# Batch loop of a hand-synchronised adaLN transformer block moved from Python unrolling to per-engine hardware loops

A Trainium2 kernel in raw Bass, reviewed for correctness before it was run.

## The reference

~~~python
import numpy as np
import jax
import jax.numpy as jnp
def _softmax(x, axis=-1):
    return jax.nn.softmax(x, axis=axis)
def _gelu(x):
    return jax.nn.gelu(x, approximate=True)
def _silu(x):
    return jax.nn.silu(x)
def _sigmoid(x):
    return jax.nn.sigmoid(x)
def _layernorm(x, axis=-1, eps=1e-05):
    m = jnp.mean(x, axis=axis, keepdims=True)
    v = jnp.var(x, axis=axis, keepdims=True)
    return (x - m) / jnp.sqrt(v + eps)
def _scatter_add(tgt, idx, src, axis=0):
    return tgt.at[idx].add(src)
def _segment_sum(src, seg, n):
    return jax.ops.segment_sum(src, seg, n)
kernel_name = 'mk_adaln_d1_jaxref_r4_82917f'
def setup_inputs(seed: int=0):
    np.random.seed(seed)
    _w = jnp.asarray
    def _L0_attn_setup():
        import jax, jax.numpy as jnp
        import numpy as np
        B, S, DIN, DIM = (1, 1024, 256, 256)
        NH, NKV = (16, 4)
        HD = DIM // NH
        GS = NH // NKV
        key = jax.random.key(seed)
        ks = jax.random.split(key, 5)
        def w(k, shape, fan_in):
            return jax.random.normal(k, shape, jnp.float32) * fan_in ** (-0.5)
        return {'x': jax.random.normal(ks[0], (B, S, DIN), jnp.float32), 'wq': w(ks[1], (DIM, DIN), DIN), 'wk': w(ks[2], (NKV * HD, DIN), DIN), 'wv': w(ks[3], (NKV * HD, DIN), DIN), 'wo': w(ks[4], (DIM, DIM), DIM)}
    _L0_attn_in = _L0_attn_setup()
    def _L0_ffn_setup():
        import jax, jax.numpy as jnp
        import numpy as np
        HIDDEN = 256
        INTER = 1024
        key = jax.random.key(seed)
        k1, k2, k3, k4, k5 = jax.random.split(key, 5)
        hidden_states = jax.random.normal(k1, (4, 512, HIDDEN), dtype=jnp.float32)
        W1 = jax.random.normal(k2, (HIDDEN, INTER), dtype=jnp.float32) * (1.0 / np.sqrt(HIDDEN))
        b1 = jax.random.normal(k3, (INTER,), dtype=jnp.float32) * 0.02
        W2 = jax.random.normal(k4, (INTER, HIDDEN), dtype=jnp.float32) * (1.0 / np.sqrt(INTER))
        b2 = jax.random.normal(k5, (HIDDEN,), dtype=jnp.float32) * 0.02
        return {'hidden_states': hidden_states, 'W1': W1, 'b1': b1, 'W2': W2, 'b2': b2}
    _L0_ffn_in = _L0_ffn_setup()
    _L0_c = _w((lambda *s: np.random.randn(*s).astype(np.float32) * 0.05)(2, 256))
    _L0_wmod = _w((lambda *s: np.random.randn(*s).astype(np.float32) * 0.05)(256, 6 * 256) * 256 ** (-0.5))
    _d = {'L0_attn_x': _L0_attn_in['x'], 'L0_attn_wq': _L0_attn_in['wq'], 'L0_attn_wk': _L0_attn_in['wk'], 'L0_attn_wv': _L0_attn_in['wv'], 'L0_attn_wo': _L0_attn_in['wo'], 'L0_ffn_W1': _L0_ffn_in['W1'], 'L0_ffn_b1': _L0_ffn_in['b1'], 'L0_ffn_W2': _L0_ffn_in['W2'], 'L0_ffn_b2': _L0_ffn_in['b2'], 'L0_c': _L0_c, 'L0_wmod': _L0_wmod}
    _x0 = _d['L0_attn_x']
    _d['L0_attn_x'] = jax.random.normal(jax.random.fold_in(jax.random.key(seed), 1), (2, 2048, 256), dtype=_x0.dtype)
    del _x0
    return _d
def reference(L0_attn_x, L0_attn_wq, L0_attn_wk, L0_attn_wv, L0_attn_wo, L0_ffn_W1, L0_ffn_b1, L0_ffn_W2, L0_ffn_b2, L0_c, L0_wmod):
    def _L0_attn_ref(x, wq, wk, wv, wo):
        import jax, jax.numpy as jnp
        import numpy as np
        B, S, DIN, DIM = (1, 1024, 256, 256)
        NH, NKV = (16, 4)
        HD = DIM // NH
        GS = NH // NKV
        b, s, _ = x.shape
        q = (x @ wq.T).reshape(b, s, NKV, GS, HD)
        k = (x @ wk.T).reshape(b, s, NKV, HD)
        v = (x @ wv.T).reshape(b, s, NKV, HD)
        scale = jnp.asarray(HD ** 0.5, x.dtype)
        att = jnp.einsum('bsgmd,btgd->bgmst', q, k) / scale
        causal = jnp.triu(jnp.ones((s, s), bool), 1)
        att = jnp.where(causal, -jnp.inf, att)
        att = jax.nn.softmax(att, axis=-1)
        ctx = jnp.einsum('bgmst,btgd->bsgmd', att, v).reshape(b, s, DIM)
        return ctx @ wo.T
    def _L0_ffn_ref(hidden_states, W1, b1, W2, b2):
        import jax, jax.numpy as jnp
        import numpy as np
        HIDDEN = 256
        INTER = 1024
        h = jax.nn.relu(jnp.einsum('bsh,hi->bsi', hidden_states, W1) + b1)
        return jnp.einsum('bsi,ih->bsh', h, W2) + b2
    x = L0_attn_x
    mod = (_silu(L0_c) @ L0_wmod).reshape(L0_c.shape[0], 6, 1, -1)
    sa, ca, ga, sb, cb, gb = (mod[:, 0], mod[:, 1], mod[:, 2], mod[:, 3], mod[:, 4], mod[:, 5])
    ga = (2 * (ga >= 0) - 1) * jnp.maximum(jnp.abs(ga), 0.25)
    gb = (2 * (gb >= 0) - 1) * jnp.maximum(jnp.abs(gb), 0.25)
    h = _layernorm(x, axis=-1) * (1 + ca) + sa
    x = x + ga * _L0_attn_ref(h, L0_attn_wq, L0_attn_wk, L0_attn_wv, L0_attn_wo)
    h = _layernorm(x, axis=-1) * (1 + cb) + sb
    x = x + gb * _L0_ffn_ref(h, L0_ffn_W1, L0_ffn_b1, L0_ffn_W2, L0_ffn_b2)
    return x
_drawn_inputs = setup_inputs
def setup_inputs(seed=0):
    import zlib
    import numpy as np
    out = dict(_drawn_inputs(seed))
    spreads = {}
    factors = {'L0_ffn_b1': 8.0, 'L0_ffn_b2': 8.0}
    for name, (base, spread) in spreads.items():
        noise = np.random.default_rng([zlib.crc32(name.encode()), seed]).standard_normal(out[name].shape)
        drawn = base * np.exp(spread * noise) if base else spread * noise
        out[name] = jnp.asarray(drawn.astype(out[name].dtype))
    for name, factor in factors.items():
        out[name] = (out[name] * factor).astype(out[name].dtype)
    return out
~~~

## The kernel before

This version passed the check below.

~~~python
from contextlib import ExitStack
import numpy as np
import concourse.bass as bass
from concourse import mybir
F32 = mybir.dt.float32
BF16 = mybir.dt.bfloat16
ACT = mybir.ActivationFunctionType
ALU = mybir.AluOpType
AX_X = mybir.AxisListType.X
B, S, D = 2, 2048, 256
HEADS, GROUPS, HD = 16, 4, 16
GH = HEADS // GROUPS
INTER = 1024
EPS = 1e-5
SCALE = float(HD) ** -0.5
P = 128
CHUNK = 512
CT = CHUNK // P
CHUNKS = S // CHUNK
TILES = S // P
DH = D // P
MT = INTER // P
HALF_HEADS = HEADS // DH
Q_PARTS = (0, 0, 0, 1, 1, 2)
K_PARTS = (0, 1, 2, 0, 1, 0)
ROWS = len(Q_PARTS) * HD
SHIFT_ROWS = ROWS + 2
VW = 32
CREDIT = 2
NEG = -3.0e38
BANKS = 8
MISC = 7
SCORE_BANKS = (0, 1, 2, 3)
MAX_BANKS = (4, 5)
OUT_BANK = 6
def make_plan():
    def maxima(c, g):
        return [("max", c, g, m, i, k) for m in range(GH) for i in range(CT) for k in range(c + 1)]
    def project(c):
        first = [("fill", "xT", c, n) for n in range(DH)]
        return first, [("fill", "q", c, n) for n in range(DH)] + [("fill", "kv", c, 0), ("fill", "v", c, 0)]
    def feed(c):
        wo = [("fill", "ctxT", c, n) for n in range(DH)] + [("fill", "wo", c, n) for n in range(CT // 2)]
        up = [("fill", "hT", c, n) for n in range(DH)] + [("fill", "up", c, n) for n in range(MT)]
        down = [("fill", "down", c, n) for n in range(CT * 2)]
        return wo, up, down
    plan = []
    first, second = project(0)
    plan += [("ln1", 0), ("fill", "mod", 0, 0), ("xn1", 0)] + first + second + [("fill", "mod", 0, 1)]
    plan += maxima(0, 0) + [("maxrows", 0, 0), ("scale",)]
    rounds = [(c, g) for c in range(CHUNKS) for g in range(GROUPS)]
    units = [(c, g, j) for c, g in rounds for j in range(CT * (c + 1))]
    start = {r: units.index((*r, 0)) for r in rounds}
    at = {n: [] for n in range(len(units))}
    for n, (c, g) in enumerate(rounds):
        length = CT * (c + 1)
        pieces = []
        if n:
            pieces.append(("fill", "oT", *rounds[n - 1]))
        if c + 1 < CHUNKS:
            first, second = project(c + 1)
            if g == 0:
                pieces += [("ln1", c + 1)] + pieces[:0]
                pieces.append(("xn1", c + 1))
                pieces += first
            elif g == 1:
                pieces += second
        if c:
            wo, up, down = feed(c - 1)
            if g == 0:
                pieces += wo[:3]
            elif g == 1:
                pieces += wo[3:] + [("ln2", c - 1), ("xn2", c - 1)] + up[:4]
            elif g == 2:
                pieces += up[4:]
            else:
                pieces += down
        for k, piece in enumerate(pieces):
            at[start[(c, g)] + k * length // len(pieces)].append(piece)
    for n in range(1, len(rounds)):
        a, z = max(0, start[rounds[n - 1]] - 2), start[rounds[n]] - 2
        steps = maxima(*rounds[n])
        for k, step in enumerate(steps):
            at[a + k * (z - a) // len(steps)].append(step)
        at[z].append(("maxrows", *rounds[n]))
    for n, unit in enumerate(units):
        plan.append(("unit", *unit))
        plan += at[n]
    wo, up, down = feed(CHUNKS - 1)
    plan += [("last", *units[-1]), ("fill", "oT", *rounds[-1])] + wo
    plan += [("ln2", CHUNKS - 1), ("xn2", CHUNKS - 1)] + up + down
    return plan
def number(plan):
    first = next(n for n, s in enumerate(plan) if s[0] == "unit")
    last = next(n for n, s in enumerate(plan) if s[0] == "last")
    fills, uses = {}, [0] * BANKS
    ring, at = (MISC,) + SCORE_BANKS, 0
    for n, step in enumerate(plan):
        if step[0] != "fill":
            continue
        if step[1] == "down" and step[3] % 4:
            fills[step] = fills[(*step[:3], step[3] - 1)]
            continue
        if first < n < last:
            bank = MISC
        else:
            bank, at = ring[at % len(ring)], at + 1
        fills[step] = (len(set(fills.values())), bank, uses[bank])
        uses[bank] += 1
    return fills, uses
def adaln_block(nc, x, w_q, w_kv, w_o, w_up, b_up, w_down, b_down, cond, w_mod, out):
    plan = make_plan()
    fills, uses = number(plan)
    N_FILLS = len(set(fills.values()))
    N_UNITS = sum(s[0] == "unit" for s in plan)
    N_MAX = sum(s[0] in ("max", "maxrows") for s in plan)
    N_ROUNDS = CHUNKS * GROUPS
    unit_no = {s[1:]: n for n, s in enumerate(s for s in plan if s[0] == "unit")}
    max_no = {s: n for n, s in enumerate(s for s in plan if s[0] in ("max", "maxrows"))}
    diag_no = {u: n for n, u in enumerate(u for u in unit_no if u[2] >= CT * u[0])}
    N_DIAG = len(diag_no)
    assert N_MAX % 2 == 0
    with ExitStack() as ctx:
        def sb(name, shape, dt=F32):
            return ctx.enter_context(nc.sbuf_tensor(name, shape, dt))
        def sem(name):
            return ctx.enter_context(nc.semaphore(name))
        psum = ctx.enter_context(nc.psum_tensor("psum", [P, BANKS, CHUNK], F32))
        wq = sb("wq", [P, DH, D])
        wkv = sb("wkv", [P, DH, P])
        wo = sb("wo", [P, DH, D])
        wup = sb("wup", [P, DH, INTER])
        wdown = sb("wdown", [P, MT, D])
        wmod = sb("wmod", [P, DH, 6 * D])
        bup = sb("bup", [P, MT])
        bdown = sb("bdown", [P, D])
        wo_g = sb("wo_g", [P, DH, D])
        wdown_g = sb("wdown_g", [P, MT, D])
        bdown_g = sb("bdown_g", [P, D])
        cnd = sb("cnd", [P, DH, B])
        cnd_e = sb("cnd_e", [P, DH, B])
        cnd_r = sb("cnd_r", [P, DH, B])
        silu = sb("silu", [P, DH, B])
        silu_rep = sb("silu_rep", [P, DH, P])
        mod = sb("mod", [P, 4 * DH])
        gate = sb("gate", [P, 2 * D])
        gate_pos = sb("gate_pos", [P, 2 * D])
        gate_abs = sb("gate_abs", [P, 2 * D])
        ident = sb("ident", [P, P])
        ident_b = sb("ident_b", [P, P], BF16)
        causal = sb("causal", [P, CHUNK])
        mhalf = sb("mhalf", [P, CT])
        xs = sb("xs", [P, CHUNKS, CT, D])
        stats = sb("stats", [P, CT, 6])
        mv = sb("mv", [P, CT, 2])
        var_eps = sb("var_eps", [P, CT])
        rstd = sb("rstd", [P, CT])
        xn = sb("xn", [P, CT, D])
        hT = sb("hT", [P, DH, CHUNK])
        part = [sb(f"part{n}", [P, DH + 1, CHUNK], BF16) for n in range(3)]
        rest = sb("rest", [P, DH + 1, CHUNK])
        vT = sb("vT", [GROUPS * HD, CHUNK])
        q_stack = sb("q_stack", [P, 2, HEADS, CHUNK], BF16)
        k_stack = sb("k_stack", [P, GROUPS, S], BF16)
        values = sb("values", [P, TILES, GROUPS, VW])
        scratch = sb("scratch", [P, 2, CHUNK])
        row_max = sb("row_max", [P, GH, CT, CHUNKS])
        neg_max = sb("neg_max", [P, GH, CT])
        neg_parts = sb("neg_parts", [P, 2, GH, CT], BF16)
        neg_rows = sb("neg_rows", [2 * GH * CT, P], BF16)
        probs = sb("probs", [P, 2, GH, CHUNK])
        o_sb = sb("o_sb", [P, CHUNK])
        inv_sum = sb("inv_sum", [P, CT, GH])
        ctx_tok = sb("ctx_tok", [P, CT, GROUPS, GH * HD])
        ctxT = sb("ctxT", [P, DH, CHUNK])
        relu = sb("relu", [P, MT, CHUNK])
        s_small = sem("small_loaded")
        s_wmod = sem("wmod_loaded")
        s_wq = sem("wq_loaded")
        s_wffn = sem("wo_wffn_loaded")
        s_x = [sem(f"x_loaded{c}") for c in range(CHUNKS)]
        s_stack = sem("stacks_loaded")
        s_negrow = sem("neg_rows_in_stack")
        s_out = [sem(f"out_stored{c}") for c in range(CHUNKS)]
        s_fill = sem("fill_ready")
        s_drained = [sem(f"bank_drained{n}") for n in range(BANKS)]
        s_max_ready = sem("max_scores_ready")
        s_max_free = sem("max_scores_free")
        s_neg = sem("neg_max_steps")
        s_scores = sem("scores_ready")
        s_exp = sem("exp_done")
        s_masked = sem("masked")
        s_pv = sem("values_done")
        s_o = sem("o_copied")
        s_const = sem("constants_ready")
        s_cleared = sem("constants_cleared")
        s_cexp = sem("cond_exp_ready")
        s_csteps = sem("cond_steps")
        s_silu = sem("silu_ready")
        s_rep = sem("silu_rep_ready")
        s_mod = sem("mod_ready")
        s_gate = sem("gate_steps")
        s_scaled = sem("weights_scaled")
        s_ln = sem("ln_steps")
        s_var = sem("var_ready")
        s_rstd = sem("rstd_ready")
        s_xn = sem("xn_ready")
        s_bias = sem("down_bias_added")
        s_hi = sem("high_part_ready")
        s_mid = sem("mid_part_ready")
        s_lo = sem("low_part_ready")
        s_vT = sem("vT_ready")
        s_apart = sem("waits_standing_alone")
        s_inv = sem("inv_sum_ready")
        STACK_DMAS = len(Q_PARTS) * (DH + 1)
        def bank_of(step):
            return fills[step][1]
        def score_bank(pair):
            return psum[:, 2 * pair:2 * pair + 2, :]
        def unit_columns(c, j):
            return max(0, j - CT * c) * P
        def slices(m, n=P):
            return slice(m * n, (m + 1) * n)
        def fills_before(step):
            return len({fills[s] for s in plan[:plan.index(step)] if s[0] == "fill"})
        def shape_oT(bank):
            return psum[:, bank, :].rearrange("p (i m v) -> p i m v", i=CT, m=GH)
        norms = [s for s in plan if s[0] in ("ln1", "ln2")]
        xns = [s for s in plan if s[0] in ("xn1", "xn2")]
        N_LN = len(norms)
        splits = [(c, n) for c in range(CHUNKS) for n in range(DH + 1)]
        N_SPLIT = len(splits)
        def wait_drained(eng, b, step):
            _, bank, k = fills[step]
            eng.wait_ge(s_drained[bank], b * uses[bank] + k + 1)
        def wait_filled(eng, b, step):
            eng.wait_ge(s_fill, b * N_FILLS + fills[step][0] + 1)
        block = ctx.enter_context(nc.Block())
        def wait_apart(eng, semaphore, value):
            eng.wait_ge(semaphore, value)
            eng.sem_inc(s_apart, 1)
        @block.sync
        def _(sp):
            for k in range(DH):
                sp.dma_start(cnd[:, k, :], cond[k * P:(k + 1) * P, :]).then_inc(s_small, 16)
            sp.dma_start(bup[:], b_up).then_inc(s_small, 16)
            sp.dma_start(bdown[:], b_down.partition_broadcast(P)).then_inc(s_small, 16)
            for b in range(B):
                for c in range(CHUNKS):
                    sp.wait_ge(s_out[c], 32 * b)
                    sp.dma_start(xs[:, c], x[b:b + 1, c * CHUNK:(c + 1) * CHUNK, :]
                                 .rearrange("a (t p) d -> p (a t) d", p=P)).then_inc(s_x[c], 16)
                for step in plan:
                    kind = step[0]
                    if kind == "fill" and step[1] in ("q", "kv"):
                        _, what, c, n = step
                        n = n if what == "q" else DH
                        sp.wait_ge(s_lo, b * N_SPLIT + splits.index((c, n)) + 1)
                        for r in range(len(Q_PARTS)):
                            if n < DH:
                                sp.dma_start(q_stack[slices(r, HD), c % 2, slices(n, HALF_HEADS), :],
                                             part[Q_PARTS[r]][:, n, :]).then_inc(s_stack, 16)
                            else:
                                sp.dma_start(k_stack[slices(r, HD), :, slices(c, CHUNK)],
                                             part[K_PARTS[r]][P // 2:P, n, :]).then_inc(s_stack, 16)
                    elif kind == "maxrows":
                        _, c, g = step
                        sp.wait_ge(s_max_free, b * N_MAX + max_no[step] + 1 + CREDIT)
                        sp.dma_start(q_stack[ROWS:SHIFT_ROWS, c % 2, slices(g, GH), :],
                                     neg_rows[:]).then_inc(s_negrow, 16)
                    elif kind == "fill" and step[1] == "down" and step[3] % 4 == 3:
                        _, _, c, n = step
                        wait_drained(sp, b, step)
                        sp.dma_start(out[b:b + 1, slices(2 * c + n // 4, CHUNK // 2), :]
                                     .rearrange("a (t p) d -> p (a t) d", p=P),
                                     xs[:, c, slices(n // 4, 2), :]).then_inc(s_out[c], 16)
            for c in range(CHUNKS):
                sp.wait_ge(s_out[c], 32 * B)
        @block.gpsimd
        def _(pool):
            nc.gpsimd.memset(ident[:], 0.0).then_inc(s_cleared, 1)
            nc.gpsimd.memset(ident_b[:], 0.0).then_inc(s_cleared, 1)
            nc.gpsimd.memset(causal[:], 0.0).then_inc(s_cleared, 1)
            nc.gpsimd.memset(mhalf[:], -0.5).then_inc(s_const, 1)
            pool.wait_ge(s_cleared, 3)
            for m in (ident, ident_b):
                nc.gpsimd.affine_select(out=m[:], in_=m[:], compare_op=ALU.not_equal, fill=1.0, base=0,
                                        pattern=[[-1, P]], channel_multiplier=1).then_inc(s_const, 1)
            nc.gpsimd.affine_select(out=causal[:, CHUNK - P:], in_=causal[:, CHUNK - P:],
                                    compare_op=ALU.is_ge, fill=NEG, base=0,
                                    pattern=[[-1, P]], channel_multiplier=1).then_inc(s_const, 1)
            for b in range(B):
                for step in plan:
                    kind = step[0]
                    if kind in ("ln1", "ln2"):
                        n = norms.index(step)
                        pool.wait_ge(s_var, b * N_LN + n + 1)
                        nc.gpsimd.tensor_tensor(rstd[:], var_eps[:], mhalf[:], ALU.pow).then_inc(s_rstd, 1)
                    elif kind == "xn2":
                        c = step[1]
                        pool.wait_ge(s_scaled, 3 * b + 3)
                        pool.wait_ge(s_xn, b * N_LN + xns.index(step) + 1)
                        nc.gpsimd.tensor_tensor(xs[:, c], xs[:, c],
                                                bdown_g[:].unsqueeze(1).to_broadcast([P, CT, D]),
                                                ALU.add).then_inc(s_bias, 1)
                    elif kind == "scale":
                        pool.wait_ge(s_gate, 5 * (b + 1))
                        pool.wait_ge(s_wffn, 48)
                        pool.wait_ge(s_small, 64)
                        pool.wait_ge(s_fill, b * N_FILLS)
                        nc.gpsimd.tensor_tensor(wo_g[:], wo[:], gate[:, 0:D].unsqueeze(1).to_broadcast([P, DH, D]),
                                                ALU.mult).then_inc(s_scaled, 1)
                        nc.gpsimd.tensor_tensor(bdown_g[:], bdown[:], gate[:, D:2 * D],
                                                ALU.mult).then_inc(s_scaled, 1)
                        nc.gpsimd.tensor_tensor(wdown_g[:], wdown[:],
                                                gate[:, D:2 * D].unsqueeze(1).to_broadcast([P, MT, D]),
                                                ALU.mult).then_inc(s_scaled, 1)
                    elif kind == "fill" and step[1] in ("q", "kv"):
                        _, what, c, n = step
                        n = n if what == "q" else DH
                        k = splits.index((c, n))
                        _, bank, k_bank = fills[step]
                        wait_apart(pool, s_drained[bank], b * uses[bank] + k_bank + 1)
                        nc.gpsimd.tensor_copy(part[1][:, n, :], rest[:, n, :]).then_inc(s_mid, 1)
                        pool.wait_ge(s_mid, b * N_SPLIT + k + 1)
                        nc.gpsimd.tensor_tensor(part[2][:, n, :], rest[:, n, :], part[1][:, n, :],
                                                ALU.subtract).then_inc(s_lo, 1)
                    elif kind == "unit" and step[1:] in diag_no:
                        u, first = unit_no[step[1:]], unit_columns(step[1], step[3])
                        for pair in range(2):
                            wait_apart(pool, s_exp, b * 2 * N_UNITS + 2 * u + pair + 1 + CREDIT)
                            p = probs[:, u % 2, slices(pair, 2), first:first + P]
                            nc.gpsimd.affine_select(out=p, in_=p, compare_op=ALU.is_ge, fill=0.0, base=0,
                                                    pattern=[[0, 2], [1, P]],
                                                    channel_multiplier=-1).then_inc(s_masked, 1)
        @block.scalar
        def _(act):
            act.dma_start(wmod[:], w_mod.rearrange("(k p) n -> p k n", p=P)).then_inc(s_wmod, 16)
            for w, src, done in ((wq, w_q, s_wq), (wkv, w_kv, s_wq), (wo, w_o, s_wffn),
                                 (wup, w_up, s_wffn), (wdown, w_down, s_wffn)):
                act.dma_start(w[:], src.rearrange("(k p) n -> p k n", p=P)).then_inc(done, 16)
            act.sem_inc(s_exp, CREDIT)
            act.wait_ge(s_small, 64)
            nc.scalar.activation(cnd_e[:], cnd[:], ACT.Exp, scale=-1.0).then_inc(s_cexp, 1)
            for b in range(B):
                for step in plan:
                    kind = step[0]
                    if kind == "unit":
                        _, c, g, j = step
                        u, first = unit_no[(c, g, j)], unit_columns(c, j)
                        for pair in range(2):
                            act.wait_ge(s_scores, b * 2 * N_UNITS + 2 * u + pair + 1)
                            nc.scalar.activation(probs[:, u % 2, slices(pair, 2), first:],
                                                 score_bank(pair)[:, :, first:], ACT.Exp,
                                                 scale=SCALE).then_inc(s_exp, 1)
                    if kind == "last" or (kind == "unit" and j == 0 and u > 0):
                        n = N_ROUNDS if kind == "last" else GROUPS * c + g
                        act.wait_ge(s_pv, b * N_ROUNDS + n)
                        nc.scalar.activation(o_sb[:], psum[:, OUT_BANK, :], ACT.Copy).then_inc(s_o, 1)
                    if kind != "fill":
                        continue
                    _, what, c, n = step
                    bank = bank_of(step)
                    src, done = psum[:, bank, :], s_drained[bank]
                    if what in ("xT", "hT"):
                        at = 0 if what == "xT" else 2 * DH
                        act.wait_ge(s_mod, 2 * b + 2)
                        wait_filled(act, b, step)
                        nc.scalar.activation(hT[:, n, :], src, ACT.Identity, scale=mod[:, at + DH + n:at + DH + n + 1],
                                             bias=mod[:, at + n:at + n + 1]).then_inc(done, 1)
                    elif what == "q":
                        if n == 0:
                            act.wait_ge(s_stack, (b * CHUNKS + c) * 16 * STACK_DMAS)
                        wait_filled(act, b, step)
                        nc.scalar.activation(part[0][:, n, :], src, ACT.Copy).then_inc(s_hi, 1)
                    elif what == "kv":
                        wait_filled(act, b, step)
                        nc.scalar.activation(vT[:], psum[0:P // 2, bank, :], ACT.Copy).then_inc(s_vT, 1)
                        nc.scalar.activation(part[0][:, DH, :], src, ACT.Copy).then_inc(s_hi, 1)
                    elif what == "ctxT":
                        wait_filled(act, b, step)
                        nc.scalar.activation(ctxT[:, n, :], src, ACT.Copy).then_inc(done, 1)
                    elif what == "up":
                        wait_filled(act, b, step)
                        nc.scalar.activation(relu[:, n, :], src, ACT.Relu, bias=bup[:, n:n + 1]).then_inc(done, 1)
        @block.vector
        def _(dve):
            dve.sem_inc(s_max_free, CREDIT)
            nc.vector.memset(k_stack[ROWS:SHIFT_ROWS, :, :], 1.0).then_inc(s_const, 1)
            nc.vector.memset(values[:], 1.0).then_inc(s_const, 1)
            dve.wait_ge(s_cexp, 1)
            nc.vector.tensor_scalar(cnd_r[:], cnd_e[:], 1.0, None, ALU.add).then_inc(s_csteps, 1)
            dve.wait_ge(s_csteps, 1)
            nc.vector.reciprocal(cnd_e[:], cnd_r[:]).then_inc(s_csteps, 1)
            dve.wait_ge(s_csteps, 2)
            nc.vector.tensor_tensor(silu[:], cnd[:], cnd_e[:], ALU.mult).then_inc(s_silu, 1)
            dve.wait_ge(s_silu, 1)
            dve.wait_ge(s_const, 6)
            for b in range(B):
                dve.wait_ge(s_fill, b * N_FILLS)
                nc.vector.tensor_copy(silu_rep[:], silu[:, :, b:b + 1].to_broadcast([P, DH, P])).then_inc(s_rep, 1)
                for step in plan:
                    kind = step[0]
                    if kind == "max":
                        _, c, g, m, i, k = step
                        n = max_no[step]
                        bank = MAX_BANKS[n % 2]
                        to = row_max[:, m, i, k:k + 1]
                        if k < c:
                            dve.wait_ge(s_max_ready, b * N_MAX + n + 1)
                            nc.vector.tensor_reduce(to, psum[:, bank, :], AX_X, ALU.max).then_inc(s_max_free, 1)
                        else:
                            wide = (i + 1) * P
                            wait_apart(dve, s_max_ready, b * N_MAX + n + 1)
                            nc.vector.tensor_tensor_reduce(scratch[:, n % 2, 0:wide], psum[:, bank, 0:wide],
                                                           causal[:, CHUNK - wide:], 1.0, NEG, ALU.add, ALU.max,
                                                           to).then_inc(s_max_free, 1)
                    elif kind == "maxrows":
                        _, c, g = step
                        n, r = max_no[step], GROUPS * c + g
                        dve.wait_ge(s_max_free, b * N_MAX + n + CREDIT)
                        nc.vector.tensor_reduce(neg_max[:], row_max[:, :, :, 0:c + 1], AX_X, ALU.max,
                                                negate=True).then_inc(s_neg, 1)
                        dve.wait_ge(s_neg, b * 3 * N_ROUNDS + 3 * r + 1)
                        nc.vector.tensor_copy(neg_parts[:, 0], neg_max[:]).then_inc(s_neg, 1)
                        dve.wait_ge(s_neg, b * 3 * N_ROUNDS + 3 * r + 2)
                        nc.vector.tensor_tensor(neg_parts[:, 1], neg_max[:], neg_parts[:, 0],
                                                ALU.subtract).then_inc(s_neg, 1)
                        dve.wait_ge(s_negrow, b * 16 * N_ROUNDS + 16 * r)
                        dve.wait_ge(s_max_ready, b * N_MAX + n + 1)
                        nc.vector.tensor_copy(neg_rows[:], psum[:].bitcast(BF16)[0:2 * GH * CT, MAX_BANKS[n % 2], 0:P])\
                            .then_inc(s_max_free, 1)
                    elif kind in ("ln1", "ln2"):
                        c, n = step[1], norms.index(step)
                        if kind == "ln1":
                            dve.wait_ge(s_x[c], 16 * b + 16)
                        else:
                            wait_drained(dve, b, ("fill", "wo", c, CT // 2 - 1))
                        for i in range(CT):
                            last = nc.vector.bn_stats(stats[:, i, :], xs[:, c, i, :])
                        last.then_inc(s_ln, 1)
                        wait_apart(dve, s_ln, b * 2 * N_LN + 2 * n + 1)
                        for i in range(CT):
                            last = nc.vector.bn_aggr(mv[:, i, :], stats[:, i, :])
                        last.then_inc(s_ln, 1)
                        dve.wait_ge(s_ln, b * 2 * N_LN + 2 * n + 2)
                        nc.vector.tensor_scalar(var_eps[:], mv[:, :, 1], EPS, None, ALU.add).then_inc(s_var, 1)
                    elif kind in ("xn1", "xn2"):
                        c, n = step[1], xns.index(step)
                        dve.wait_ge(s_rstd, b * N_LN + n + 1)
                        dve.wait_ge(s_fill, b * N_FILLS + fills_before(step))
                        for i in range(CT):
                            last = nc.vector.tensor_scalar(xn[:, i, :], xs[:, c, i, :], mv[:, i, 0:1],
                                                           rstd[:, i:i + 1], ALU.subtract, ALU.mult)
                        last.then_inc(s_xn, 1)
                    if kind != "fill":
                        continue
                    _, what, c, n = step
                    bank = bank_of(step)
                    done = s_drained[bank]
                    if what == "mod" and n == 0:
                        wait_filled(dve, b, step)
                        to = mod[:].rearrange("p (a s h) -> p a s h", a=2, s=2)
                        of = psum[:, bank, 0:8 * DH].rearrange("p (a s h e) -> p a s h e", a=2, s=2, h=DH)
                        nc.vector.tensor_copy(to[:, :, 0, :], of[:, :, 0, :, 0]).then_inc(s_mod, 1)
                        nc.vector.tensor_scalar(to[:, :, 1, :], of[:, :, 1, :, 0], 1.0, None, ALU.add).then_inc(s_mod, 1)
                        dve.wait_ge(s_mod, 2 * b + 2)
                        dve.sem_inc(done, 1)
                    elif what == "mod":
                        wait_filled(dve, b, step)
                        dve.wait_ge(s_scaled, 3 * b)
                        nc.vector.tensor_scalar(gate_pos[:], psum[:, bank, :], 0.0, 2.0, ALU.is_ge,
                                                ALU.mult).then_inc(s_gate, 1)
                        nc.vector.tensor_copy(gate[:], psum[:, bank, :]).then_inc(s_gate, 1)
                        dve.wait_ge(s_gate, 5 * b + 2)
                        dve.sem_inc(done, 1)
                        nc.vector.scalar_tensor_tensor(gate_abs[:], gate[:], -1.0, gate[:], ALU.mult,
                                                       ALU.max).then_inc(s_gate, 1)
                        dve.wait_ge(s_gate, 5 * b + 3)
                        nc.vector.tensor_scalar(gate_abs[:], gate_abs[:], 0.25, None, ALU.max).then_inc(s_gate, 1)
                        dve.wait_ge(s_gate, 5 * b + 4)
                        nc.vector.scalar_tensor_tensor(gate[:], gate_pos[:], -1.0, gate_abs[:], ALU.add,
                                                       ALU.mult).then_inc(s_gate, 1)
                    elif what in ("q", "kv"):
                        n = n if what == "q" else DH
                        dve.wait_ge(s_hi, b * N_SPLIT + splits.index((c, n)) + 1)
                        nc.vector.tensor_tensor(rest[:, n, :], psum[:, bank, :], part[0][:, n, :],
                                                ALU.subtract).then_inc(done, 1)
                    elif what == "v":
                        wait_filled(dve, b, step)
                        nc.vector.tensor_copy(values[:, slices(c, CT), :, 0:HD],
                                              psum[:, bank, 0:CT * GROUPS * HD]
                                              .rearrange("p (t g d) -> p t g d", t=CT, g=GROUPS)).then_inc(done, 1)
                    elif what == "oT":
                        r = GROUPS * c + n
                        o = shape_oT(bank)
                        wait_filled(dve, b, step)
                        nc.vector.reciprocal(inv_sum[:], o[:, :, :, HD]).then_inc(s_inv, 1)
                        dve.wait_ge(s_inv, b * N_ROUNDS + r + 1)
                        nc.vector.tensor_tensor(ctx_tok[:, :, n, :].rearrange("p i (m d) -> p i m d", m=GH),
                                                o[:, :, :, 0:HD],
                                                inv_sum[:].unsqueeze(3).to_broadcast([P, CT, GH, HD]),
                                                ALU.mult).then_inc(done, 1)
                    elif what == "wo" or (what == "down" and n % 4 == 3):
                        if what == "down":
                            n = n // 4
                            dve.wait_ge(s_bias, b * CHUNKS + c + 1)
                        wait_filled(dve, b, step)
                        to = xs[:, c, slices(n, 2), :]
                        nc.vector.tensor_tensor(to, psum[:, bank, :].rearrange("p (t d) -> p t d", t=2), to,
                                                ALU.add).then_inc(done, 1)
        @block.tensor
        def _(pe):
            pe.wait_ge(s_const, 6)
            pe.wait_ge(s_wmod, 16)
            pe.wait_ge(s_wq, 32)
            def values_of(b, u, c, g, j):
                first = unit_columns(c, j)
                if j == 0:
                    pe.wait_ge(s_o, b * N_ROUNDS + GROUPS * c + g)
                    wait_drained(pe, b, ("fill", "v", c, 0))
                pe.wait_ge(s_exp, b * 2 * N_UNITS + 2 * u + 2 + CREDIT)
                if (c, g, j) in diag_no:
                    pe.wait_ge(s_masked, b * 2 * N_DIAG + 2 * diag_no[(c, g, j)] + 2)
                ends = j == CT * (c + 1) - 1
                for m in range(GH):
                    last = nc.tensor.matmul(psum[slices(m, VW), OUT_BANK, first:], values[:, j, g, :],
                                            probs[:, u % 2, m, first:], start=(j == 0), stop=ends,
                                            skip_group_check=True)
                if ends:
                    last.then_inc(s_pv, 1)
            for b in range(B):
                before = None
                for step in plan:
                    kind = step[0]
                    if kind == "unit":
                        _, c, g, j = step
                        u, first = unit_no[(c, g, j)], unit_columns(c, j)
                        if u == 0:
                            for s in plan[:plan.index(step)]:
                                if s[0] == "fill" and bank_of(s) in SCORE_BANKS:
                                    wait_drained(pe, b, s)
                        if j == 0:
                            pe.wait_ge(s_negrow, b * 16 * N_ROUNDS + 16 * (GROUPS * c + g + 1))
                        for pair in range(2):
                            pe.wait_ge(s_exp, b * 2 * N_UNITS + 2 * u + pair - 1 + CREDIT)
                            for h in range(2 * pair, 2 * pair + 2):
                                last = nc.tensor.matmul(psum[:, SCORE_BANKS[h], first:],
                                                        k_stack[0:SHIFT_ROWS, g, slices(j)],
                                                        q_stack[0:SHIFT_ROWS, c % 2, GH * g + h, first:],
                                                        start=True, stop=True)
                            last.then_inc(s_scores, 1)
                        if before:
                            values_of(b, *before)
                        before = (u, c, g, j)
                    elif kind == "last":
                        values_of(b, *before)
                    elif kind == "max":
                        _, c, g, m, i, k = step
                        n = max_no[step]
                        wide = CHUNK if k < c else (i + 1) * P
                        if (g, m, i, k) == (0, 0, 0, 0):
                            pe.wait_ge(s_stack, (b * CHUNKS + c + 1) * 16 * STACK_DMAS)
                        pe.wait_ge(s_max_free, b * N_MAX + n - 1 + CREDIT)
                        nc.tensor.matmul(psum[:, MAX_BANKS[n % 2], 0:wide],
                                         q_stack[0:ROWS, c % 2, GH * g + m, slices(i)],
                                         k_stack[0:ROWS, g, k * CHUNK:k * CHUNK + wide],
                                         start=True, stop=True).then_inc(s_max_ready, 1)
                    elif kind == "maxrows":
                        _, c, g = step
                        n = max_no[step]
                        pe.wait_ge(s_neg, b * 3 * N_ROUNDS + 3 * (GROUPS * c + g) + 3)
                        pe.wait_ge(s_max_free, b * N_MAX + n - 1 + CREDIT)
                        nc.tensor.transpose(psum[:].bitcast(BF16)[0:2 * GH * CT, MAX_BANKS[n % 2], 0:P],
                                            neg_parts[:].rearrange("p a m i -> p (a m i)"),
                                            ident_b[:]).then_inc(s_max_ready, 1)
                    if kind != "fill":
                        continue
                    _, what, c, n = step
                    _, bank, k_bank = fills[step]
                    to = psum[:, bank, :]
                    if not (what == "down" and n % 4):
                        pe.wait_ge(s_drained[bank], b * uses[bank] + k_bank)
                    if what == "mod" and n == 0:
                        pe.wait_ge(s_rep, b + 1)
                        for col, (which, half) in enumerate((w, h) for w in (0, 1, 3, 4) for h in range(DH)):
                            for k in range(DH):
                                last = nc.tensor.matmul(to[:, 2 * col:2 * col + 2],
                                                        wmod[:, k, slices(which * DH + half)],
                                                        silu_rep[:, k, 0:2], start=(k == 0), stop=(k == DH - 1))
                    elif what == "mod":
                        for col, which in enumerate((2, 5)):
                            for k in range(DH):
                                last = nc.tensor.matmul(to[:, slices(col, D)], silu_rep[:, k, :],
                                                        wmod[:, k, slices(which, D)],
                                                        start=(k == 0), stop=(k == DH - 1))
                    elif what in ("xT", "hT"):
                        pe.wait_ge(s_xn, b * N_LN + xns.index(("xn1" if what == "xT" else "xn2", c)) + 1)
                        for i in range(CT):
                            last = nc.tensor.transpose(to[:, slices(i)], xn[:, i, slices(n)], ident[:])
                    elif what in ("q", "kv"):
                        for k in range(DH):
                            if n == 0:
                                wait_drained(pe, b, ("fill", "xT", c, k))
                            w = wq[:, k, slices(n)] if what == "q" else wkv[:, k, :]
                            last = nc.tensor.matmul(to, w, hT[:, k, :], start=(k == 0), stop=(k == DH - 1))
                    elif what == "v":
                        wait_apart(pe, s_vT, b * CHUNKS + c + 1)
                        for i in range(CT):
                            last = nc.tensor.transpose(to[:, slices(i, GROUPS * HD)], vT[:, slices(i)],
                                                       ident[0:GROUPS * HD, 0:GROUPS * HD])
                    elif what == "oT":
                        pe.wait_ge(s_o, b * N_ROUNDS + GROUPS * c + n + 1)
                        for i in range(CT):
                            last = nc.tensor.transpose(to[:, slices(i)], o_sb[:, slices(i)], ident[:])
                    elif what == "ctxT":
                        wait_drained(pe, b, ("fill", "oT", c, GROUPS - 1))
                        for i in range(CT):
                            last = nc.tensor.transpose(to[:, slices(i)],
                                                       ctx_tok[:, i].rearrange("p g d -> p (g d)")[:, slices(n)],
                                                       ident[:])
                    elif what == "wo":
                        pe.wait_ge(s_scaled, 3 * b + 3)
                        for i in range(2):
                            for k in range(DH):
                                wait_drained(pe, b, ("fill", "ctxT", c, k))
                                last = nc.tensor.matmul(to[:, slices(i, D)], ctxT[:, k, slices(2 * n + i)],
                                                        wo_g[:, k, :], start=(k == 0), stop=(k == DH - 1))
                    elif what == "up":
                        for k in range(DH):
                            if n == 0:
                                wait_drained(pe, b, ("fill", "hT", c, k))
                            last = nc.tensor.matmul(to, wup[:, k, slices(n)], hT[:, k, :],
                                                    start=(k == 0), stop=(k == DH - 1))
                    elif what == "down":
                        i, half = n % 4 // 2, n % 2
                        for k in range(half * MT // 2, (half + 1) * MT // 2):
                            if n < 2:
                                wait_drained(pe, b, ("fill", "up", c, k))
                            last = nc.tensor.matmul(to[:, slices(i, D)], relu[:, k, slices(2 * (n // 4) + i)],
                                                    wdown_g[:, k, :], start=(k == 0), stop=(k == MT - 1))
                    if not (what == "down" and n % 4 < 3):
                        last.then_inc(s_fill, 1)
def kernel(L0_attn_x, L0_attn_wq, L0_attn_wk, L0_attn_wv, L0_attn_wo, L0_ffn_W1, L0_ffn_b1, L0_ffn_W2, L0_ffn_b2,
           L0_c, L0_wmod):
    import concourse.bacc as bacc
    from concourse.bass_utils import run_bass_kernel_spmd
    def by_channel(w, heads):
        return w.reshape(heads, HD, D).transpose(1, 0, 2).reshape(heads * HD, D)
    wq = np.asarray(L0_attn_wq).reshape(DH, HALF_HEADS * HD, D)
    w_q = np.concatenate([by_channel(w, HALF_HEADS) for w in wq], 0).T
    w_kv = np.concatenate([np.asarray(L0_attn_wv), by_channel(np.asarray(L0_attn_wk), GROUPS)], 0).T
    arrays = {
        "x": np.asarray(L0_attn_x), "w_q": w_q, "w_kv": w_kv, "w_o": np.asarray(L0_attn_wo).T,
        "w_up": np.asarray(L0_ffn_W1), "b_up": np.asarray(L0_ffn_b1).reshape(MT, P).T,
        "w_down": np.asarray(L0_ffn_W2), "b_down": np.asarray(L0_ffn_b2),
        "cond": np.asarray(L0_c).T, "w_mod": np.asarray(L0_wmod),
    }
    arrays = {name: np.ascontiguousarray(a) for name, a in arrays.items()}
    nc = bacc.Bacc("TRN2", target_bir_lowering=False, num_devices=1)
    args = [nc.dram_tensor(name, a.shape, mybir.dt.from_np(a.dtype), kind="ExternalInput").ap()
            for name, a in arrays.items()]
    out = nc.dram_tensor("out", (B, S, D), F32, kind="ExternalOutput").ap()
    adaln_block(nc, *args, out)
    r = run_bass_kernel_spmd(nc, [arrays], core_ids=[0])
    return r.results[0]["out"]
~~~

## The change

The block handles two batch elements with one step plan that is identical for both. Instead of emitting that plan twice per engine, each of the five engines now emits it once inside its own `Fori(0, B)` loop. Every semaphore threshold that uses `b` becomes an expression in the loop register. The three places that address data by batch, namely the `x` load, the `out` store and the `silu` column, use `bass.ds(b, 1)`. This halves the emitted program and leaves the order of work unchanged.

~~~diff
--- before.py
+++ after.py
@@ -244,12 +244,12 @@
             for k in range(DH):
                 sp.dma_start(cnd[:, k, :], cond[k * P:(k + 1) * P, :]).then_inc(s_small, 16)
             sp.dma_start(bup[:], b_up).then_inc(s_small, 16)
             sp.dma_start(bdown[:], b_down.partition_broadcast(P)).then_inc(s_small, 16)
-            for b in range(B):
+            with sp.Fori(0, B) as b:
                 for c in range(CHUNKS):
                     sp.wait_ge(s_out[c], 32 * b)
-                    sp.dma_start(xs[:, c], x[b:b + 1, c * CHUNK:(c + 1) * CHUNK, :]
+                    sp.dma_start(xs[:, c], x[bass.ds(b, 1), c * CHUNK:(c + 1) * CHUNK, :]
                                  .rearrange("a (t p) d -> p (a t) d", p=P)).then_inc(s_x[c], 16)
                 for step in plan:
                     kind = step[0]
                     if kind == "fill" and step[1] in ("q", "kv"):
@@ -270,9 +270,9 @@
                                      neg_rows[:]).then_inc(s_negrow, 16)
                     elif kind == "fill" and step[1] == "down" and step[3] % 4 == 3:
                         _, _, c, n = step
                         wait_drained(sp, b, step)
-                        sp.dma_start(out[b:b + 1, slices(2 * c + n // 4, CHUNK // 2), :]
+                        sp.dma_start(out[bass.ds(b, 1), slices(2 * c + n // 4, CHUNK // 2), :]
                                      .rearrange("a (t p) d -> p (a t) d", p=P),
                                      xs[:, c, slices(n // 4, 2), :]).then_inc(s_out[c], 16)
             for c in range(CHUNKS):
                 sp.wait_ge(s_out[c], 32 * B)
@@ -288,9 +288,9 @@
                                         pattern=[[-1, P]], channel_multiplier=1).then_inc(s_const, 1)
             nc.gpsimd.affine_select(out=causal[:, CHUNK - P:], in_=causal[:, CHUNK - P:],
                                     compare_op=ALU.is_ge, fill=NEG, base=0,
                                     pattern=[[-1, P]], channel_multiplier=1).then_inc(s_const, 1)
-            for b in range(B):
+            with pool.Fori(0, B) as b:
                 for step in plan:
                     kind = step[0]
                     if kind in ("ln1", "ln2"):
                         n = norms.index(step)
@@ -341,9 +341,9 @@
                 act.dma_start(w[:], src.rearrange("(k p) n -> p k n", p=P)).then_inc(done, 16)
             act.sem_inc(s_exp, CREDIT)
             act.wait_ge(s_small, 64)
             nc.scalar.activation(cnd_e[:], cnd[:], ACT.Exp, scale=-1.0).then_inc(s_cexp, 1)
-            for b in range(B):
+            with act.Fori(0, B) as b:
                 for step in plan:
                     kind = step[0]
                     if kind == "unit":
                         _, c, g, j = step
@@ -395,11 +395,11 @@
             dve.wait_ge(s_csteps, 2)
             nc.vector.tensor_tensor(silu[:], cnd[:], cnd_e[:], ALU.mult).then_inc(s_silu, 1)
             dve.wait_ge(s_silu, 1)
             dve.wait_ge(s_const, 6)
-            for b in range(B):
+            with dve.Fori(0, B) as b:
                 dve.wait_ge(s_fill, b * N_FILLS)
-                nc.vector.tensor_copy(silu_rep[:], silu[:, :, b:b + 1].to_broadcast([P, DH, P])).then_inc(s_rep, 1)
+                nc.vector.tensor_copy(silu_rep[:], silu[:, :, bass.ds(b, 1)].to_broadcast([P, DH, P])).then_inc(s_rep, 1)
                 for step in plan:
                     kind = step[0]
                     if kind == "max":
                         _, c, g, m, i, k = step
@@ -528,9 +528,9 @@
                                             probs[:, u % 2, m, first:], start=(j == 0), stop=ends,
                                             skip_group_check=True)
                 if ends:
                     last.then_inc(s_pv, 1)
-            for b in range(B):
+            with pe.Fori(0, B) as b:
                 before = None
                 for step in plan:
                     kind = step[0]
                     if kind == "unit":
~~~

## The check

The check is the build for the chip, then a run in the instruction-level simulator with its race detector on. The run must end, and the outputs must be finite and agree with the reference within bounds. The ways it can end:

A. it passes
B. a data race: two accesses to the same memory (SBUF, PSUM or DRAM) that nothing orders, a PSUM bank conflict among them
C. a semaphore race: a wait that different increments can meet, or an increment or clear that is not ordered with a wait and can change what the wait sees
D. deadlock or hang: instructions wait on each other for ever, whether the build finds the cycle, the simulator stops, or the run times out
E. NaN or inf turns up in an output or on the way
F. wrong values: finite, but they differ from the reference by more than the check allows
G. a read of memory that was never written or still holds another tile's data, or an access out of bounds
H. the build refuses the kernel: no space, an operand or instruction that the hardware rules do not allow, or a check of the builder such as low-precision accumulation
I. the chip stops the program with an error

## The review, before the run

The edit touches five loop headers and three slices. The executed sequence should equal the unrolled one that passed, unless something depends on `b` in Python or the build rejects a runtime value.

**Python use of `b`.** No `if`, list index or dictionary key in any body uses `b`. It appears only in wait thresholds and in the three rewritten slices. `wait_drained`, `wait_filled` and `values_of` take `b` as an argument, so each engine uses its own register. `before = None` sits inside the PE loop and is trace-time state. The `last` step consumes the final unit, so nothing carries over a back edge.

**Physical slots per trip.** A rolled body must use the same slots every trip.
- Units: 4 groups × 4·(1+2+3+4) = 160, even, so `probs[:, u % 2]` repeats.
- Maxima: 4·(16·10 + 4) = 656, even and asserted, so `MAX_BANKS[n % 2]` and `scratch` repeat.
- Four chunks make `c % 2` for `q_stack` repeat.

The unrolled code already chose these slots without `b`.

**Counts per trip against multipliers.**
- `s_fill`: 26 per chunk × 4 + 2 `mod` = 106 = `N_FILLS`. Three of every four `down` steps give no increment and share a number.
- `s_drained`: 8 fills before the first unit and 17 after the last go round the five-bank ring. Banks 0 to 3 get 5 each and bank 7 gets 5 + 81 = 86. Each numbered fill has exactly one drain increment.
- `s_exp` 320, `s_masked` 128, `s_pv` and `s_o` 16, `s_neg` 48, `s_negrow` 256.
- `s_stack`: 18 × 16 per chunk, matching `(b * CHUNKS + c + 1) * 16 * STACK_DMAS`.
- `s_out[c]`: two stores, 32 per trip, matching `32 * b` and the final 64.
- `s_gate` 5, `s_scaled` 3, `s_mod` 2, `s_rep` 1, each matching its multiplier.

The credits `act.sem_inc(s_exp, CREDIT)` and `dve.sem_inc(s_max_free, CREDIT)` stay before the loops and are not repeated. The lowest threshold on these two semaphores is positive: 0 + 0 − 1 + 2 = 1.

**Reuse across the back edge.** No barrier or semaphore clear is written, so thresholds stay absolute.
- `xs[:, c]`: reloaded after `s_out[c] >= 32 * b`.
- `silu_rep`: rewritten after `s_fill >= b * N_FILLS`, when PE has finished reading it.
- `gate`: guarded by `s_scaled >= 3 * b`.
- `wo_g`, `wdown_g`: guarded by Pool's `s_fill >= b * N_FILLS`.
- Score banks: PE drains earlier fills at `u == 0`. Tail fills come after `last`, whose `s_exp` wait covers the last exponentials.

These are the same waits that passed when unrolled.

**Dynamic slices.** `x[bass.ds(b, 1), ...]` and `out[bass.ds(b, 1), ...]` keep a size-1 leading axis, so `"a (t p) d -> p (a t) d"` sees the same shape and strides. Only the DRAM offset is dynamic, from 0 to 1, which is in bounds. `silu[:, :, bass.ds(b, 1)]` shifts a free-dimension offset by one fp32 element, so it stays aligned and partition dim 0 is unchanged. `silu` is complete before the loop through `s_silu`.

**Numerics and initialisation.** The operations and their order are the same. `ident`, `causal`, the ones in `values` and the ones rows of `k_stack` are written before the loops and never overwritten. The value copy writes only `0:HD`, leaving the ones column intact.

**Least trusted place.** Build support for runtime thresholds deserves the least trust. Hundreds of distinct waits per engine need a multiply and an add into registers. PE uses about fifteen multipliers, plus repeated values such as the eight `up` drains read again by `down`. If such values stay live through the long body, register pressure rises. A rough count is a few dozen live at worst, and most thresholds are used once or twice close together. A second exposure is a register-valued wait folded into an instruction that cannot carry one. The `wait_apart` helper already isolates several waits. Neither is a visible fault.

Chances: A 0.75, B 0.03, C 0.04, D 0.04, E 0.01, F 0.02, G 0.01, H 0.09, I 0.01.

Forecast: A.

## The result

The version passed the check.

## Which parts matter

Each of these was run through the same check:

- the change without its part at lines 248 to 251 (from `for b in range(B):`) of the kernel before: passed the check
- the change without its part at lines 399 to 401 (from `for b in range(B):`) of the kernel before: passed the check

## Why

The check decides the main point: the build accepted all five `Fori(0, B)` loops, and the simulator found no race, hang or wrong value. The same work with every loop unrolled had also passed.

**Thresholds stay absolute.** Each multiplier of `b` equals the increments of one trip.
- `s_fill` gets 26 × 4 + 2 = 106, which is `N_FILLS`.
- `s_drained` gets 5 on banks 0 to 3 and 86 on bank 7, as in `b * uses[bank]`.
- The two max semaphores get 656 each.
- `s_hi`, `s_mid` and `s_lo` get 12, and `s_ln` gets 16.
- `s_vT` and `s_bias` get 4, and `s_inv` gets 16.

No semaphore is cleared in the loops, so trip 1 continues the count that trip 0 left.

**Credits are given once.** `act.sem_inc(s_exp, CREDIT)` stands before the ScalarE loop.
- In trip 1, unit 1, pair 0, PE waits for 320 + 2 − 1 + 2 = 323. That means 321 exponentials, the last of them unit 0, pair 0 of that trip.
- With the credit inside the loop, 319 would be enough. PE could then overwrite a score bank that ScalarE had not yet read. Not run.

**Slot choice repeats.** `n % 2` picks the max bank, and `n` restarts each trip.
- At trip 1, `n` = 0, PE waits for 656 − 1 + 2 = 657, which is 655 finished steps, the last being 654. That step used the same bank.
- With an odd count the wait would miss the last user of that bank. `assert N_MAX % 2 == 0` guards this.

**Buffers reused over the back edge.**
- `xs[:, c]` is reloaded after `sp.wait_ge(s_out[c], 32 * b)`, and two stores of 16 give that 32.
- `silu_rep` is rewritten after `dve.wait_ge(s_fill, b * N_FILLS)`.
- `k_stack` and `q_stack` have no direct guard against late readers. The DMAs of their split parts wait for `s_lo`, which goes back through Pool, VectorE and ScalarE to a PE fill of the new trip. The DMA of the two shift rows of `q_stack` waits for `s_max_free`, which goes back through VectorE to a PE transpose of the new trip. PE issues both after every matmul of the old trip, and matmuls complete in program order.
- `values` is protected the same way through the `v` fill.

**Addresses.** `bass.ds(b, 1)` keeps the size-1 axis, so the `rearrange` sees the same shape. Only the start moves: by one batch in `x` and `out`, and by one fp32 element in `silu`.

**The runs with a part left out.**
- With SP's loop and `x` slice put back to Python form, the check passed. That run left `out[bass.ds(b, 1), ...]` in place with a Python integer.
- With VectorE's loop and `silu` slice put back, it passed too.

So neither part is needed for the pass. An unrolled engine also works beside four looped ones, which fits loops that meet only through the kernel's own semaphores.

**Not settled.** Variants that keep only the Pool, ScalarE or PE loop unrolled were not run. No trip count other than 2 was run. How the builder lowers a wait on an expression in `b`, and how close it came to its register limit, is not shown.

## On a chip

The simulator pass does not show the chip's handling of register-held start addresses: the Trainium skill ("SBUF — State Buffer") says such an address escapes the back end's alignment check. By the code, `silu[:, :, bass.ds(b, 1)]` moves by one 4-byte element, so it stays aligned in both trips. No chip run is shown, and nothing shown gives the time cost of the five back edges.

## The review in hindsight

The forecast was right. The deciding step was that `b` appears "only in wait thresholds and in the three rewritten slices". With multipliers matched to the increments of one trip, this reduced the question to whether the build accepts runtime values. The 0.09 on H was put on the right open question.

Two points were thin. "Hundreds of distinct waits per engine" is not true of SP: its body has 4 + 12 + 16 + 8 = 40. The estimate of "a few dozen live at worst" was not derived from the code.

The list of buffers reused across the back edge also left out `k_stack`, `q_stack` and `values`. These are also covered by the chain from new PE work through `s_lo`, `s_max_free` or the `v` fill. The remark that the same waits passed when unrolled covered them only indirectly.

## What to carry to other kernels

When an unrolled loop becomes one hardware loop per engine, check that the loop variable never decides anything in Python. Check that each threshold's multiplier equals the increments of one trip, and that starting credits stay outside the loop. Check that every alternating slot has an even count per trip. For buffers without their own guard, trace the chain of waits back to an engine whose program order separates the trips, and check that the old trip's accesses there have completed, not just been issued, when the chain starts.
